# Output stage of the second convolution: deeper residual ring, final stores moved to the sync queue, and reordered late loads in the attention loop

A Trainium2 kernel in raw Bass, reviewed for correctness before it was run.

## The reference

~~~python
import numpy as np
import jax
import jax.numpy as jnp
def _softmax(x, axis=-1):
    return jax.nn.softmax(x, axis=axis)
def _gelu(x):
    return jax.nn.gelu(x, approximate=True)
def _silu(x):
    return jax.nn.silu(x)
def _sigmoid(x):
    return jax.nn.sigmoid(x)
def _layernorm(x, axis=-1, eps=1e-5):
    m = jnp.mean(x, axis=axis, keepdims=True)
    v = jnp.var(x, axis=axis, keepdims=True)
    return (x - m) / jnp.sqrt(v + eps)
def _scatter_add(tgt, idx, src, axis=0):
    return tgt.at[idx].add(src)
def _segment_sum(src, seg, n):
    return jax.ops.segment_sum(src, seg, n)
kernel_name = 'mk_adj_resnorm_d2_adj_512_d5411a'
def setup_inputs(seed: int = 0):
    np.random.seed(seed)
    _w = jnp.asarray
    def _rec_inputs():
        import jax
        import jax.numpy as jnp
        _gk = jax.random.key(seed)
        x = -0.0002928 + 1 * jax.random.normal(jax.random.fold_in(_gk, 1), (4096, 512), jnp.float32)
        _a = jax.random.bernoulli(jax.random.fold_in(_gk, 2), 0.00390625, (4096, 4096))
        _a = jnp.logical_or(_a, jnp.swapaxes(_a, -1, -2))
        _a = jnp.logical_or(_a, jnp.eye(4096, dtype=bool))
        _af = _a.astype(jnp.float32)
        _af = _af * jax.random.uniform(jax.random.fold_in(_gk, 3), (4096, 4096), jnp.float32, 0.05, 5.41998)
        adj = _af
        return x, adj
    x, adj = _rec_inputs()
    def _L0_gnn_setup():
        import jax, jax.numpy as jnp
        import numpy as np
        N = 8192
        D = 512
        key = jax.random.key(seed)
        ks = jax.random.split(key, 6)
        s = 1.0 / np.sqrt(D)
        return {'x': jax.random.normal(ks[0], (N, D), jnp.float32), 'spatial_encoding': jax.random.normal(ks[1], (N, N), jnp.float32), 'edge_encoding': jax.random.normal(ks[2], (N, N), jnp.float32), 'Wq': jax.random.normal(ks[3], (D, D), jnp.float32) * s, 'bq': jnp.zeros((D,), jnp.float32), 'Wk': jax.random.normal(ks[4], (D, D), jnp.float32) * s, 'bk': jnp.zeros((D,), jnp.float32), 'Wv': jax.random.normal(ks[5], (D, D), jnp.float32) * s, 'bv': jnp.zeros((D,), jnp.float32)}
    _L0_gnn_all = _L0_gnn_setup()
    _L0_gnn_in = {k: v for k, v in _L0_gnn_all.items() if k in ('Wq', 'bq', 'Wk', 'bk', 'Wv', 'bv', )}
    del _L0_gnn_all
    def _L1_gnn_setup():
        import jax, jax.numpy as jnp
        import numpy as np
        N, NFEAT, NHID = (10000, 512, 128)
        key = jax.random.key(seed)
        k_x, k_adj, k_w1, k_b1, k_w2, k_b2 = jax.random.split(key, 6)
        x = jax.random.normal(k_x, (N, NFEAT), dtype=jnp.float32)
        adj = jax.random.uniform(k_adj, (N, N), dtype=jnp.float32)
        s1 = 1.0 / np.sqrt(NHID)
        s2 = 1.0 / np.sqrt(NFEAT)
        W1 = jax.random.uniform(k_w1, (NFEAT, NHID), minval=-s1, maxval=s1, dtype=jnp.float32)
        b1 = jax.random.uniform(k_b1, (NHID,), minval=-s1, maxval=s1, dtype=jnp.float32)
        W2 = jax.random.uniform(k_w2, (NHID, NFEAT), minval=-s2, maxval=s2, dtype=jnp.float32)
        b2 = jax.random.uniform(k_b2, (NFEAT,), minval=-s2, maxval=s2, dtype=jnp.float32)
        return {'x': x, 'adj': adj, 'W1': W1, 'b1': b1, 'W2': W2, 'b2': b2}
    _L1_gnn_all = _L1_gnn_setup()
    _L1_gnn_in = {k: v for k, v in _L1_gnn_all.items() if k in ('W1', 'b1', 'W2', 'b2', )}
    del _L1_gnn_all
    return {
        "x": x,
        "adj": adj,
        "L0_gnn_Wq": _L0_gnn_in["Wq"],
        "L0_gnn_bq": _L0_gnn_in["bq"],
        "L0_gnn_Wk": _L0_gnn_in["Wk"],
        "L0_gnn_bk": _L0_gnn_in["bk"],
        "L0_gnn_Wv": _L0_gnn_in["Wv"],
        "L0_gnn_bv": _L0_gnn_in["bv"],
        "L1_gnn_W1": _L1_gnn_in["W1"],
        "L1_gnn_b1": _L1_gnn_in["b1"],
        "L1_gnn_W2": _L1_gnn_in["W2"],
        "L1_gnn_b2": _L1_gnn_in["b2"],
    }
def reference(x, adj, L0_gnn_Wq, L0_gnn_bq, L0_gnn_Wk, L0_gnn_bk, L0_gnn_Wv, L0_gnn_bv, L1_gnn_W1, L1_gnn_b1, L1_gnn_W2, L1_gnn_b2):
    import jax
    import jax.numpy as jnp
    def _L0_gnn_ref(x, spatial_encoding, edge_encoding, Wq, bq, Wk, bk, Wv, bv):
        import jax, jax.numpy as jnp
        import numpy as np
        N = 8192
        D = 512
        q = x @ Wq.T + bq
        k = x @ Wk.T + bk
        v = x @ Wv.T + bv
        scale = 1.0 / jnp.sqrt(jnp.asarray(q.shape[-1], q.dtype))
        a = q @ k.T * scale + spatial_encoding + edge_encoding
        attn = jax.nn.softmax(a, axis=-1)
        return attn @ v
    def _L1_gnn_ref(x, adj, W1, b1, W2, b2):
        import jax, jax.numpy as jnp
        import numpy as np
        N, NFEAT, NHID = (10000, 512, 128)
        h = jax.nn.relu(adj @ (x @ W1) + b1)
        out = adj @ (h @ W2) + b2
        return out
    x = _layernorm(x + _L0_gnn_ref(x, adj, adj, L0_gnn_Wq, L0_gnn_bq, L0_gnn_Wk, L0_gnn_bk, L0_gnn_Wv, L0_gnn_bv), axis=-1)
    x = _layernorm(x + _L1_gnn_ref(x, adj, L1_gnn_W1, L1_gnn_b1, L1_gnn_W2, L1_gnn_b2), axis=-1)
    return x
_drawn_inputs = setup_inputs
def setup_inputs(seed=0):
    import zlib
    import numpy as np
    out = dict(_drawn_inputs(seed))
    spreads = {'L0_gnn_bq': (0.0, 0.396), 'L0_gnn_bk': (0.0, 2.0), 'L0_gnn_bv': (0.0, 0.1)}
    factors = {'L1_gnn_b1': 23.096, 'L1_gnn_b2': 64.0}
    for name, (base, spread) in spreads.items():
        noise = np.random.default_rng([zlib.crc32(name.encode()), seed]).standard_normal(out[name].shape)
        drawn = base * np.exp(spread * noise) if base else spread * noise
        out[name] = jnp.asarray(drawn.astype(out[name].dtype))
    for name, factor in factors.items():
        out[name] = (out[name] * factor).astype(out[name].dtype)
    return out
~~~

## The kernel before

This version passed the check below.

Parts that the change does not touch are left out, as marked.

~~~python
import math
from contextlib import ExitStack
import concourse.bass as bass
from concourse import mybir
F32 = mybir.dt.float32
F16 = mybir.dt.float16
BF16 = mybir.dt.bfloat16
U32 = mybir.dt.uint32
ALU = mybir.AluOpType
ACT = mybir.ActivationFunctionType
AX = mybir.AxisListType.X
ALL_MAX = bass.bass_isa.ReduceOp.max
P = 128
N, D, F = 4096, 512, 128
KD = D // P
NT = N // P
BANK = 512
XG = 4
XS = 4
X_FIRST = 2
FIRST = XG * X_FIRST
SP_GROUPS = 4
KB = N // BANK
NS = NT * KB
RING = 10
AR = 13
S_BANKS = 4
V_BANKS = 4
PT = 3
EXP_LAG = 9
LO_LAG = 10
ADJ_LAG = 9
LAG = 12
AHEAD = 3
STATS_AT, NORM_AT, X1_AT, XT_AT, Y_AT, YOUT_AT, RES_AT = 4, 5, 6, 6, 3, 4, 5
GT_AT = 3
EPS = 1e-5
TOP = 2.0 ** 13
TINY = 2.0 ** -40
EXP_BITS = 0x7F800000
LOGIT = 0.5 / math.sqrt(D)
P_UP = 2.0 ** 12
X1_UP = 2.0 ** 10
Y_DOWN = 2.0 ** -18
Z_DOWN = 2.0 ** -13
CW = BANK
NC = N // CW
TW = CW // P
NB = 2 * KB
HALVES = NC * NB
UNITS = NC * KB
SLOTS = 15
Z_RING = 2
O_RING = 4
LAST = NC - 1
ORDER = [[LAST] + list(range(LAST)), [LAST] + list(range(LAST))[::-1]]
KEYS = [list(range(KB)), ORDER[0]]
TAIL = NS - KB
OUT_AT = 1
Z_LO_AT = 2
W2_MAX_AT, W2_SCALE_AT, W2_HI_AT, W2_LO_AT = NB + 8, NB + 11, NB + 12, NB + 14
END = 2 * HALVES - NB
PIECES = ((0, 2), (2, 1), (3, 1))
PIECE_OF = [p for p, (_, count) in enumerate(PIECES) for _ in range(count)]
END_AT = {(0, 2): 24, (0, 4): 25, (0, 5): 26, (0, 7): 27, (1, 3): 28, (1, 6): 29, (2, 3): 30}
H_AT, H_OUT_AT = 4, 5
X1_LAST = 8
X1_EARLY = 7
TAIL_BUFFERS = (2, 0, 1) * 2 + (2, 0) + (3, 1, 2, 0) * 2
Y_EARLY = 3
O_AT = (4, 7, 10, 13)
STATS_DELAY, NORM_DELAY, STORE_DELAY = 1, 5, 6
Y_LAST = (11, 14)
ADJ_AT = (1, 2, 4, 5, 7, 8, 10, 11)
Y_DRAM = NT - 4
def batch(t):
    return 0 if t < FIRST else 1
def x_tiles_at(t):
    if t < FIRST - 3:
        return [t + XS + 1] if t + XS + 1 < FIRST else []
    if t <= FIRST:
        return {FIRST - 3: [FIRST, FIRST + 1], FIRST - 2: [FIRST + 2], FIRST - 1: [FIRST + 3],
                FIRST: [FIRST + 4, FIRST + 5]}[t]
    return [t + XS + 1] if t + XS + 1 < NT else []
def unit_plan():
    loads, holds, slot_of = [], {}, {}
    free = [(0, slot) for slot in range(SLOTS)]
    for conv in range(2):
        for k, ic in enumerate(ORDER[conv]):
            for i, kb in enumerate(KEYS[conv]):
                n = (NC * conv + k) * KB + i
                if (ic, kb) not in slot_of:
                    after, slot = free.pop(0)
# ... lines 94 to 108 left out
def output_plan(delay):
# ... lines 110 to 112 left out
    return at
def output_tile(n):
    return TW * ORDER[1][n // TW] + n % TW
def output_rows(n):
    t = output_tile(n)
    return slice(P * t, P * (t + 1))
def gnn_program(nc, x, adj, wq, bq, wk, bk, wv, bv, w1, b1, w2, b2, out, x1_dram, g_dram, at_dram, y_dram):
    with ExitStack() as ctx:
        def sb(name, shape, dt):
            return ctx.enter_context(nc.sbuf_tensor(name, shape, dt))
        def sem(name):
            return ctx.enter_context(nc.semaphore(name))
# ... lines 125 to 175 left out
        v_hl = xv[:, :, :].bitcast(F16).rearrange("p t (two d) -> p t two d", two=2)
        psp = [tsp[:, i, :] for i in range(2)]
        p_places = psp + [gT[:, i, :] for i in range(2)]
        p_buffer, p_before = p_buffers()
        def p_split(e):
            return p_places[p_buffer[e]]
        asp = [tsp[:, 2 + i, :] for i in range(2)]
        pT = [tsp[:, 4 + i, :].rearrange("p (b n) -> p b n", n=P) for i in range(PT)]
        aT = [tsp[:, 7 + i, :] for i in range(2)]
        wq_raw, wk_raw, wv_raw = (adj_in[:, KD * i:KD * (i + 1), :] for i in range(3))
        w1_raw = adj_in[:, 12, :]
        wvT = flat(ring[:, 0:4, :]).bitcast(F16).rearrange("p (two k e) -> p two k e", two=2, k=KD)
        m_hl = flat(ring[:, 4:8, :]).bitcast(F16).rearrange("p (two k e) -> p two k e", two=2, k=KD)
        x_split = [ring[:, 8, :].bitcast(F16), ring[:, 9, :].bitcast(F16), x1s[:, :],
                   w1_hl[:, :, :].rearrange("p two n -> p (two n)")]
        g_out = [flat(tsp[:, 4 * i:4 * (i + 1), :]).rearrange("p (two k n) -> p two k n", two=2, k=KD) for i in range(2)]
        bv_row = x1T[:, :, :].rearrange("p b n -> p (b n)").bitcast(F32)
        c_row = xr[:, :]
        v_row = [tsp[:, 8, :].bitcast(F32), adj_in[:, 9, :]]
        g_row = [adj_in[:, 10 + i, :] for i in range(2)]
        unused = gT[:, 1, 0:D].bitcast(BF16)
        part_g, part_u = (tsp[:, 4 + i, :].bitcast(F32) for i in range(2))
        ones = tsp[:, 6, :].bitcast(F32)[:, 0:P]
        x_junk = tsp[:, 7, :].bitcast(mybir.dt.float8e4)
        y_hl = xT[:, 0:2, :, :, :].rearrange("p a b c n -> p (a b c n)").rearrange("p (t two f) -> p t two f", two=2, f=F)
        h_flat = flat(xv[:, 6 * TW:8 * TW, :]).bitcast(F16)
        h_hl = h_flat.rearrange("p (c two t f) -> p c two t f", c=NC, two=2, f=F)
        h_part = h_flat.rearrange("p (c two n) -> p c two n", c=NC, two=2)
        slots = [xT[:, 2 + i, :, :, :].rearrange("p b c n -> p (b c n)") for i in range(6)]
        slots += [flat(adj_in[:, 4 * i:4 * (i + 1), :]).bitcast(F16) for i in range(3)]
        slots += [flat(xv[:, TW * i:TW * (i + 1), :]).bitcast(F16) for i in range(6)]
        slots = [s.rearrange("p (r b n) -> p r b n", r=TW, n=P) for s in slots]
        assert len(slots) == SLOTS
        inv_h, inv_z = c_all, a_row
        ident = flat(junk[:, :, :]).bitcast(F32)[:, 0:P]
        hs = [ring[:, i, :] for i in range(2)]
        z_hl = [ring[:, 4 + i, :].bitcast(F16) for i in range(Z_RING)]
        w2_hl = ring[:, 8, :].bitcast(F16)
        w2_s, b2_row = ring[:, 6, :], ring[:, 7, :]
        o_row = [tsp[:, i, :].bitcast(F32) for i in range(O_RING)]
        x1_res = [tsp[:, O_RING + i, :].bitcast(F32) for i in range(O_RING)]
        bank = [ctx.enter_context(nc.psum_tensor(f"bank{i}", [P, BANK], F32)) for i in range(8)]
        m_bank = bank[0:4]
        v_bank = bank[4:4 + V_BANKS]
        wv_bank = bank[4:8]
        def queries_bank(n):
            return bank[n % 2] if n < NT - XG else bank[6 + n % 2]
        s_bank = bank[0:4]
        u_bank = bank[4:6]
        y_bank = bank[6]
        acc_bank = bank[0:2]
        o_bank = [bank[2], bank[3], bank[7]]
        end_bank = [bank[1], bank[4], bank[5]]
        at_bank = bank[2:4]
        ht_bank = bank[4:6]
        x1t_bank = bank[7]
# ... lines 232 to 241 left out
        d_ast = [sem(f"d_ast{i}") for i in range(2)]
        d_xr, d_x1, d_x1t = sem("d_xr"), sem("d_x1"), sem("d_x1t")
        d_y = [sem(f"d_y{i}") for i in range(2)]
        d_unit = [sem(f"d_unit{i}") for i in range(SLOTS)]
        d_res = [sem(f"d_res{i}") for i in range(O_RING)]
        d_out = [sem(f"d_out{i}") for i in range(O_RING)]
        p_wv, p_pre, p_v, p_g, p_qk, p_pv, p_y, p_adj, p_x1, p_unit, p_h, p_o, p_end = (
            sem("p_" + s) for s in "wv pre v g qk pv y adj x1 unit h o end".split())
        a_w2, v_w2, v_z, v_o = sem("a_w2"), sem("v_w2"), sem("v_z"), sem("v_o")
        a_bias, a_xs, a_wv, a_m, a_w1, a_xt, a_v, a_gf, a_g, a_sum_s, a_exp, a_p, a_ah, a_x1, a_y, a_hs, a_h, a_z, a_o = (
            sem("a_" + s) for s in "bias xs wv m w1 xt v gf g sum exp p ah x1 y hs h z o".split())
        v_st, v_part, v_sc, v_wv, v_gb, v_m, v_w1, v_sm, v_sx, v_xt, v_sv, v_sg, v_scales, v_c, v_vf, v_v, v_g = (
            sem("v_" + s) for s in "st part sc wv gb m w1 sm sx xt sv sg scales c vf v g".split())
        v_add, v_max, v_bias, v_rs, v_sa, v_p, v_al, v_r, v_var, v_x1, v_xl, v_y, v_sh, v_h, v_or, v_ovar, v_chain = (
            sem("v_" + s) for s in "add max bias rs sa p al r var x1 xl y sh h or ovar chain".split())
        g_ar, g_asum, g_rstd, g_res, g_norm, g_orstd, g_set, g_id = (
# ... lines 258 to 261 left out
        def _(sp):
# ... lines 263 to 319 left out
            load_gt(1)
            sp.dma_start(xr[:, :], x[0:P, :]).then_inc(d_xr, 16)
            sp.wait_ge(a_v, NT)
            sp.wait_ge(v_v, NT)
# ... lines 324 to 339 left out
            units_dram = at_dram.rearrange("(c r k) p n -> c k p r n", r=TW, k=KB)
            def load_y(kb):
                sp.wait_ge(p_qk, TAIL + 2)
                for i in range(2):
# ... lines 344 to 346 left out
            def load_first_unit(kb):
                if Y_EARLY <= kb < Y_DRAM // TW:
                    load_y(kb)
                if kb < 6:
                    sp.wait_ge(p_qk, TAIL + kb + 3)
                else:
                    sp.wait_ge(p_adj, 3 + 4 * (kb - 6))
                    sp.wait_ge(v_al, TAIL)
# ... lines 355 to 358 left out
            def load_unit(l):
# ... lines 360 to 362 left out
                elif slot == 8:
                    sp.wait_ge(p_adj, KB)
                    sp.wait_ge(v_al, TAIL)
                else:
                    sp.wait_ge(p_pv, TAIL + slot - 8)
                last = KB * (TW * ic + TW - 1) + kb
                sp.wait_ge(d_ast[last % 2], 16 * (last // 2 + 1))
                sp.dma_start(slots[slot].rearrange("p r b n -> p r (b n)"), units_dram[ic, kb]).then_inc(d_unit[slot], 16)
            def store_x1(j):
                sp.wait_ge(v_x1, j + 1)
                sp.dma_start(x1_dram[P * j:P * (j + 1), :], xr[:, :]).then_inc(d_x1, 16)
            def transpose_x1(j):
                sp.wait_ge(a_x1, j + 1)
                sp.wait_ge(v_xl, j + 1)
                if j >= 1:
                    sp.wait_ge(p_y, j)
                sp.dma_start_transpose(x1T[:, :, :], x1s[:, :]).then_inc(d_x1t, 16)
                if j + 1 < NT:
                    sp.wait_ge(d_x1, 16 * (j + 1))
                    sp.dma_start(xr[:, :], x[P * (j + 1):P * (j + 2), :]).then_inc(d_xr, 16)
            for s in range(NS + 1):
                r, kb = divmod(s, KB)
                e = s - LO_LAG
                if 0 <= e < NS:
                    transpose_p(e)
                if s == NS:
                    transpose_x1(NT - 3)
                    transpose_p(TAIL - 1)
                a = s - ADJ_LAG
                if 0 < a <= NS:
                    store_at(a - 1)
                if 0 <= a < TAIL:
                    transpose_adj(a)
                if s == 4:
                    store_g(NT // XG - 1)
                    for q in (10, 11):
                        load_adj(q)
                if 9 < s + AHEAD < NS and s + AHEAD >= 12:
                    q = s + AHEAD
                    if q == AR - 1:
                        sp.wait_ge(a_w1, 1)
                        sp.wait_ge(v_w1, 1)
                    if q >= AR:
                        sp.wait_ge(v_al, q - AR + 1)
                    load_adj(q)
                if 0 <= s - (NS - Y_EARLY) < Y_EARLY:
                    load_y(s - (NS - Y_EARLY))
                if kb == GT_AT and 1 <= r < NT - 1:
                    sp.wait_ge(p_qk, KB * r)
                    load_gt(r + 1)
                if s >= 2 * KB:
                    if kb == X1_AT:
                        store_x1(r - 2)
                    if kb == XT_AT + 1 and r < NT - 1:
                        transpose_x1(r - 2)
                if s >= 3 * KB and kb == RES_AT:
                    j = r - 3
                    if j < Y_DRAM:
                        sp.wait_ge(a_y, j + 1)
                        sp.wait_ge(v_y, j + 1)
                        sp.dma_start(y_dram[j], y_st[:, j % 2, :, :].rearrange("p two f -> p (two f)")).then_inc(d_y[j % 2], 16)
            for i in range(KB):
                transpose_p(TAIL + i)
                if i == 1:
                    store_at(TAIL - 1)
                if i == 3:
                    store_x1(NT - 2)
                if i == 6:
                    sp.wait_ge(p_x1, 1)
                    sp.wait_ge(d_x1, 16 * (NT - 1))
                    sp.dma_start(xr[:, :], x[P * (NT - 1):P * NT, :]).then_inc(d_xr, 16)
                if i % 2:
                    load_first_unit(i // 2)
            for kb in range(KB // 2, KB):
                load_first_unit(kb)
            for l in range(KB, KB + 2):
                load_unit(l)
            store_x1(NT - 1)
            sp.dma_start(w2_s, w2[:, :]).then_inc(d_late, 16)
            sp.dma_start(b2_row, b2.rearrange("(o d) -> o d", o=1).broadcast_to([P, D])).then_inc(d_late, 16)
            for l in range(KB + 2, len(loads)):
                load_unit(l)
        @block.tensor
        def _(pe):
            def product(dst, pairs):
                for i, (ah, al, bh, bl) in enumerate(pairs):
                    pe.matmul(dst, ah, bh, start=(i == 0), stop=False)
                    pe.matmul(dst, ah, bl, start=False, stop=False)
                    last = pe.matmul(dst, al, bh, start=False, stop=(i == len(pairs) - 1))
                return last
            def accumulate(dst, pairs):
                for i, (a, b) in enumerate(pairs):
                    last = pe.matmul(dst, a, b, start=(i == 0), stop=(i == len(pairs) - 1))
                return last
            def wv_transposes():
                pe.wait_ge(d_wv, 16)
                pe.wait_ge(g_id, 2)
                for j in range(KD):
# ... lines 461 to 569 left out
            def adj_transposes(kb):
                if kb == 0:
                    pe.wait_ge(g_id, 4)
                    pe.wait_ge(v_add, NS)
                if kb >= 2:
                    pe.wait_ge(v_al, TAIL + kb - 1)
# ... lines 576 to 593 left out
            def o_rows(n):
# ... lines 595 to 604 left out
                if n >= 3:
                    pe.wait_ge(v_or, n - 2)
                zh, zl = (z_hl[k % Z_RING][:, CW * part + P * i:CW * part + P * (i + 1)] for part in range(2))
                product(o_bank[n % 3][:, :], [(zh, zl, w2_hl[:, 0:D], w2_hl[:, D:2 * D])]).then_inc(p_o, 1)
            outputs = output_plan(0)
            for at in range(END):
# ... lines 611 to 632 left out
                if b == 0 and n > NC + 1:
                    pe.wait_ge(a_z, n - NC - 1)
                    pe.wait_ge(v_z, n - NC - 1)
                dst = acc_bank[n % 2][:, :].rearrange("p (i c) -> p i c", i=TW)
                for j in range(2 * half, 2 * half + 2):
# ... lines 638 to 648 left out
                for tile in outputs[at]:
                    o_rows(tile)
            pe.wait_ge(a_z, NC - 2)
            pe.wait_ge(v_z, NC - 2)
            for piece, (first, count) in enumerate(PIECES):
                dst = end_bank[piece][:, 0:P * count].rearrange("p (i c) -> p i c", i=count)
# ... lines 655 to 671 left out
        def _(act):
# ... lines 673 to 752 left out
            def exponentials(e):
# ... lines 754 to 766 left out
                elif before is None:
                    act.wait_ge(p_qk, TAIL if p_buffer[e] == 2 else NS)
                else:
                    act.wait_ge(d_pt[before % PT], 16 * (before // PT + 1))
# ... lines 771 to 787 left out
            def x1_hi(r):
# ... lines 789 to 791 left out
                else:
                    for i in range(XS):
                        act.wait_ge(d_xt[i], 16 * len(range(i, NT, XS)))
                act.activation(x1s[:, 0:D], xr[:, :], ACT.Copy, scale=X1_UP).then_inc(a_x1, 1)
            def last_x1_hi(r):
                act.wait_ge(p_x1, r - (NT - 3))
# ... lines 798 to 837 left out
            def h_out(c):
                if c == 0:
                    act.wait_ge(v_sh, 1)
                    act.wait_ge(v_p, NS)
                act.wait_ge(p_unit, NB * (c + 1))
                if c >= 2:
                    act.wait_ge(p_h, c - 1)
                for i in range(TW):
                    n = TW * ORDER[0][c] + i
                    act.activation(hs[c % 2][:, P * i:P * (i + 1)], acc_bank[c % 2][:, P * i:P * (i + 1)], ACT.Relu,
                                   bias=col["b1_s"], scale=inv_h[:, n:n + 1]).then_inc(a_hs, 1)
            def h_hi(c):
                act.wait_ge(p_h, c + 1)
                act.activation(h_part[:, c, 0, :], ht_bank[c % 2][:, :], ACT.Copy).then_inc(a_h, 1)
            def o_normalise(n):
                act.wait_ge(g_orstd, n + 1)
                i = n % O_RING
                o = o_row[i]
                act.activation(o, o, ACT.Identity, bias=shift[:, i:i + 1], scale=rstd[:, i:i + 1]).then_inc(a_o, 1)
            def load_residual(n):
                act.dma_start(x1_res[n % O_RING], x1_dram[output_rows(n), :]).then_inc(d_res[n % O_RING], 16)
            def store_output(n):
                act.wait_ge(a_o, n + 1)
                act.dma_start(out[output_rows(n), :], o_row[n % O_RING]).then_inc(d_out[n % O_RING], 16)
                if n + O_RING < NT:
                    act.wait_ge(v_or, n + 1)
                    load_residual(n + O_RING)
            def z_out(n):
                act.wait_ge(p_unit, NB * (NC + n + 1))
                if n >= Z_RING:
                    act.wait_ge(p_o, TW * (n - Z_RING + 1))
                act.activation(z_hl[n % Z_RING][:, 0:CW], acc_bank[n % 2][:, :], ACT.Copy, scale=Z_DOWN).then_inc(a_z, 1)
            def z_end(piece):
                act.wait_ge(p_end, piece + 1)
                if piece == 0:
                    act.wait_ge(p_o, TW * (NC - Z_RING))
                first, count = PIECES[piece]
                act.activation(z_hl[(NC - 1) % Z_RING][:, P * first:P * (first + count)], end_bank[piece][:, 0:P * count],
                               ACT.Copy, scale=Z_DOWN).then_inc(a_z, 1)
            normed, stored = output_plan(NORM_DELAY), output_plan(STORE_DELAY)
            for at in range(END):
                n, b = divmod(at, NB)
                conv, k = divmod(n, NC)
                if at == 5:
                    y_hi(NT - 1)
                if n >= 1 and b == OUT_AT:
                    if n <= NC:
                        h_out(n - 1)
                    else:
                        z_out(n - NC - 1)
                if 1 <= n <= NC and b == H_OUT_AT:
                    h_hi(n - 1)
                if at == W2_HI_AT:
                    act.wait_ge(v_w2, 2)
                    act.activation(w2_hl[:, 0:D], w2_s, ACT.Identity, scale=col["s_w2"]).then_inc(a_w2, 1)
                if conv == 1 and k == 0 and b == NB // 2:
                    act.wait_ge(d_x1, 16 * NT)
                    act.wait_ge(p_pv, NS)
                    for i in range(2):
                        act.wait_ge(d_ast[i], 16 * TAIL // 2)
                        act.wait_ge(d_at[i], 16 * TAIL // 2)
                    for tile in range(O_RING):
                        load_residual(tile)
                for tile in normed[at]:
                    o_normalise(tile)
                for tile in stored[at]:
                    store_output(tile)
            def finish(tile):
                o_normalise(tile)
                store_output(tile)
            for tile in range(NT - 2 * TW):
                if any(tile in stored[at] for at in range(END, 2 * HALVES)):
                    if any(tile in normed[at] for at in range(END, 2 * HALVES)):
                        o_normalise(tile)
                    store_output(tile)
                if tile == NT - 2 * TW - 2:
                    z_out(NC - 2)
            finish(24)
            finish(25)
            z_end(0)
            finish(26)
            finish(27)
            z_end(1)
            finish(28)
            finish(29)
            z_end(2)
            finish(30)
            act.wait_ge(v_o, 1)
            act.dma_start(out[output_rows(NT - 1), :], o_row[(NT - 1) % O_RING]).then_inc(d_out[(NT - 1) % O_RING], 16)
            for i in range(O_RING):
                act.wait_ge(d_out[i], 16 * (NT // O_RING))
        @block.vector
        def _(dve):
            chained = [0]
            def link(ins):
                chained[0] += 1
                ins.then_inc(v_chain, 1)
                dve.wait_ge(v_chain, chained[0])
            def abs_max(dst, src):
                return dve.tensor_reduce(dst, src, AX, ALU.max, apply_absolute_value=True)
            def power(dst, src):
                link(dve.tensor_scalar(dst, src, TINY, None, ALU.max))
                link(dve.tensor_scalar(dst.bitcast(U32), dst.bitcast(U32), EXP_BITS, None, ALU.bitwise_and))
            def scale_of(dst, power_of):
                link(dve.reciprocal(dst, power_of))
                return dve.tensor_scalar(dst, dst, TOP, None, ALU.mult)
            def minus_hi(dst, src, scale, hi):
                return dve.scalar_tensor_tensor(dst, src, scale, hi, ALU.mult, ALU.subtract)
            def partial(dst, rows, weight, e):
                if e == 0:
                    link(dve.tensor_scalar(dst, rows[:, 0, :], weight[:, 0:1], None, ALU.mult))
                elif e < KD - 1:
                    link(dve.scalar_tensor_tensor(dst, rows[:, e, :], weight[:, e:e + 1], dst, ALU.mult, ALU.add))
                else:
                    dve.scalar_tensor_tensor(dst, rows[:, e, :], weight[:, e:e + 1], dst, ALU.mult, ALU.add).then_inc(v_part, 1)
            def second_half_sum():
                dve.wait_ge(d_x[1], 16)
                link(dve.tensor_reduce(x_sum[:, 2:3], flat(xv[:, XG + XG // 2:2 * XG, :]), AX, ALU.add,
                                       apply_absolute_value=True))
            def wv_lo(k):
# ... lines 958 to 985 left out
            def v_full(t):
# ... lines 987 to 989 left out
                dve.scalar_tensor_tensor(v_row[t % 2], v_bank[t % V_BANKS][:, :], col[f"k_v{batch(t)}"], bv_row,
                                         ALU.mult, ALU.add).then_inc(v_vf, 1)
            def v_lo(t):
                dve.wait_ge(a_v, t + 1)
# ... lines 994 to 1012 left out
            link(dve.tensor_tensor(bqk[:, :], bq_c[:, :], bk_c[:, :], ALU.mult))
            dve.tensor_reduce(col["c0p"], bqk[:, :], AX, ALU.add).then_inc(v_part, 1)
            dve.wait_ge(v_sc, 1)
            wv_lo(0)
# ... lines 1017 to 1043 left out
            def query_bias(t):
                dve.wait_ge(d_x[t // XG], 16)
                dve.tensor_tensor_reduce(unused, xv[:, t, :], c_row, 1.0, 0.0, ALU.mult, ALU.add, c_all[:, t:t + 1]).then_inc(v_c, 1)
            xt_lo(XS)
            dve.wait_ge(a_bias, 1)
# ... lines 1049 to 1091 left out
            def add_adj(s):
# ... lines 1093 to 1097 left out
                dve.scalar_tensor_tensor(t, s_bank[s % S_BANKS][:, :], col[f"k_l{batch(s // KB)}{batch(TW * (s % KB))}"], adj_in[:, s % AR, :],
                                         ALU.mult, ALU.add).then_inc(v_add, 1)
            def row_max(s):
                r, kb = divmod(s, KB)
                dve.wait_ge(v_add, s + 1)
                if kb == 0 and r >= 2:
                    dve.wait_ge(v_bias, r - 1)
                dve.tensor_reduce(r_max[:, r % 2, kb:kb + 1], ring[:, s % RING, :], AX, ALU.max).then_inc(v_max, 1)
            def exp_bias(r):
                dve.wait_ge(v_max, KB * (r + 1))
# ... lines 1108 to 1113 left out
            def adj_sum(r):
                dve.wait_ge(a_sum_s, KB * (r + 1))
                dve.tensor_reduce(a_row[:, r:r + 1], a_sum[:, r % 2, :], AX, ALU.add).then_inc(v_rs, 1)
            def adj_scale(r):
                dve.wait_ge(g_asum, r + 1)
# ... lines 1119 to 1121 left out
            def p_lo(e):
                dve.wait_ge(a_p, e + 1)
                minus_hi(p_split(e)[:, BANK:2 * BANK], ring[:, e % RING, :], col[f"p_up{batch(TW * (e % KB))}"], p_split(e)[:, 0:BANK]).then_inc(v_p, 1)
            def adj_lo(a):
                r = a // KB
# ... lines 1127 to 1133 left out
            def attention_rows(r):
                dve.wait_ge(p_pv, KB * (r + 1))
                dve.wait_ge(a_exp, KB * (r + 1))
                dve.wait_ge(d_xr, 16 * (r + 1))
                link(dve.tensor_reduce(col["u0"], r_sum[:, r % 2, :], AX, ALU.add))
                link(dve.reciprocal(col["u1"], col["u0"]))
                link(dve.tensor_scalar(col["u0"], col["u1"], col["k_u"], None, ALU.mult))
                dve.scalar_tensor_tensor(xr[:, :], u_bank[r % 2][:, :], col["u0"], xr[:, :], ALU.mult, ALU.add).then_inc(v_r, 1)
                dve.wait_ge(v_r, r + 1)
                link(dve.bn_stats(bn[:, :], xr[:, :]))
                link(dve.bn_aggr(mv[:, 0, :], bn[:, :]))
                dve.tensor_scalar(veps[:, 0:1], mv[:, 0, 1:2], EPS, None, ALU.add).then_inc(v_var, 1)
            def normalise(r):
                dve.wait_ge(g_rstd, r + 1)
                dve.tensor_scalar(xr[:, :], xr[:, :], mv[:, 0, 0:1], rstd[:, 0:1], ALU.subtract, ALU.mult).then_inc(v_x1, 1)
            def x1_lo(r):
                dve.wait_ge(a_x1, r + 1)
                minus_hi(x1s[:, D:2 * D], xr[:, :], X1_UP, x1s[:, 0:D]).then_inc(v_xl, 1)
            def last_x1_lo(r):
                dve.wait_ge(a_x1, r + 1)
# ... lines 1154 to 1209 left out
                    last_x1_lo(NT - 2)
            for kb in range(KB // 2, KB):
                last_adj_lo(kb)
            conv_scales()
            y_lo(NT - 2)
            attention_rows(NT - 1)
            normalise(NT - 1)
            last_x1_lo(NT - 1)
            def o_stats(n):
                i = n % O_RING
                o = o_row[i]
                dve.wait_ge(p_o, n + 1)
                dve.wait_ge(g_res, n + 1)
                if n >= O_RING:
                    dve.wait_ge(d_out[n % O_RING], 16 * (n // O_RING))
                dve.scalar_tensor_tensor(o, o_bank[n % 3][:, :], inv_o[:, output_tile(n):output_tile(n) + 1], x1_res[n % O_RING],
                                         ALU.mult, ALU.add).then_inc(v_or, 1)
                dve.wait_ge(v_or, n + 1)
                link(dve.bn_stats(bn[:, :], o))
                if n >= O_RING:
                    dve.wait_ge(g_orstd, n - O_RING + 1)
                link(dve.bn_aggr(mv[:, i, :], bn[:, :]))
                dve.tensor_scalar(veps[:, i:i + 1], mv[:, i, 1:2], EPS, None, ALU.add).then_inc(v_ovar, 1)
            def h_lo(c):
                dve.wait_ge(a_h, c + 1)
                dve.tensor_tensor(h_part[:, c, 1, :], ht_bank[c % 2][:, :], h_part[:, c, 0, :], ALU.subtract).then_inc(v_h, 1)
            def z_lo(n):
                dve.wait_ge(a_z, n + 1)
                minus_hi(z_hl[n % Z_RING][:, CW:2 * CW], acc_bank[n % 2][:, :], Z_DOWN, z_hl[n % Z_RING][:, 0:CW]).then_inc(v_z, 1)
            def z_end_lo(piece):
                first, count = PIECES[piece]
                z = z_hl[(NC - 1) % Z_RING]
                dve.wait_ge(a_z, NC + piece)
                minus_hi(z[:, CW + P * first:CW + P * (first + count)], end_bank[piece][:, 0:P * count], Z_DOWN,
                         z[:, P * first:P * (first + count)]).then_inc(v_z, 1)
            measured = output_plan(STATS_DELAY)
            for at in range(END):
                n, b = divmod(at, NB)
                if at == 5:
                    y_lo(NT - 1)
                if 1 <= n <= NC and b == H_OUT_AT:
                    h_lo(n - 1)
                if at == W2_MAX_AT:
                    dve.wait_ge(d_late, 32)
                    abs_max(col["st_w2"], w2_s).then_inc(v_w2, 1)
                if at == W2_SCALE_AT:
                    dve.wait_ge(g_ar, 6)
                    power(col["e_w2"], col["mx_w2"])
                    scale_of(col["s_w2"], col["e_w2"]).then_inc(v_w2, 1)
                    dve.wait_ge(v_w2, 2)
                    link(dve.tensor_scalar(inv_o[:, :], inv_z[:, :], col["e_w2"], 1 / (TOP * Z_DOWN), ALU.mult, ALU.mult))
                if at == W2_LO_AT:
                    dve.wait_ge(a_w2, 1)
                    minus_hi(w2_hl[:, D:2 * D], w2_s, col["s_w2"], w2_hl[:, 0:D]).then_inc(v_w2, 1)
# ... lines 1264 to 1280 left out
            dve.wait_ge(g_orstd, NT)
            dve.tensor_scalar(o_row[i], o_row[i], mv[:, i, 0:1], rstd[:, i:i + 1], ALU.subtract, ALU.mult).then_inc(v_o, 1)
        @block.gpsimd
        def _(pool):
# ... lines 1285 to 1302 left out
            pool.partition_all_reduce(col["mx_w1"], col["st_w1"], P, ALL_MAX).then_inc(g_ar, 1)
            pool.wait_ge(g_set, 2)
            for s in range(KB - 1, NS + 2 * KB):
                r, kb = divmod(s, KB)
                if kb == KB - 1 and r < NT:
                    pool.wait_ge(v_rs, r + 1)
                    pool.partition_all_reduce(a_all[:, r:r + 1], a_row[:, r:r + 1], P, ALL_MAX).then_inc(g_asum, 1)
                if s >= 2 * KB and kb == STATS_AT:
                    pool.wait_ge(v_var, r - 1)
                    pool.tensor_tensor(rstd[:, 0:1], veps[:, 0:1], col["minus_half"], ALU.pow).then_inc(g_rstd, 1)
                if s == NS:
                    pool.wait_ge(a_sum_s, NS)
                    identity(1)
            def residual(n):
                pool.wait_ge(d_res[n % O_RING], 16 * (n // O_RING + 1))
                pool.tensor_tensor(x1_res[n % O_RING], x1_res[n % O_RING], b2_row, ALU.add).then_inc(g_res, 1)
            pool.wait_ge(v_w2, 1)
            pool.partition_all_reduce(col["mx_w2"], col["st_w2"], P, ALL_MAX).then_inc(g_ar, 1)
            pool.wait_ge(d_late, 32)
            for n in range(3):
                residual(n)
            for n in range(NT - 1):
                i = n % O_RING
                pool.wait_ge(v_ovar, n + 1)
                if n >= O_RING:
                    pool.wait_ge(a_o, n - O_RING + 1)
                pool.tensor_tensor(minus_mean[:, i:i + 1], mv[:, i, 0:1], col["minus_one"], ALU.mult).then_inc(g_norm, 1)
                pool.tensor_tensor(rstd[:, i:i + 1], veps[:, i:i + 1], col["minus_half"], ALU.pow).then_inc(g_norm, 1)
                pool.wait_ge(g_norm, 2 * (n + 1))
                pool.tensor_tensor(shift[:, i:i + 1], minus_mean[:, i:i + 1], rstd[:, i:i + 1], ALU.mult).then_inc(g_orstd, 1)
                if n + 3 < NT:
                    residual(n + 3)
            i = (NT - 1) % O_RING
            pool.wait_ge(v_ovar, NT)
            pool.wait_ge(a_o, NT - O_RING)
            pool.tensor_tensor(rstd[:, i:i + 1], veps[:, i:i + 1], col["minus_half"], ALU.pow).then_inc(g_orstd, 1)
_INPUTS = ["x", "adj", "L0_gnn_Wq", "L0_gnn_bq", "L0_gnn_Wk", "L0_gnn_bk", "L0_gnn_Wv", "L0_gnn_bv",
           "L1_gnn_W1", "L1_gnn_b1", "L1_gnn_W2", "L1_gnn_b2"]
def kernel(**inputs):
    import numpy as np
    import concourse.bacc as bacc
    from concourse.bass_utils import run_bass_kernel_spmd
    nc = bacc.Bacc("TRN2", target_bir_lowering=False, num_devices=1)
    arrays = {f"in_{name}": np.ascontiguousarray(inputs[name]) for name in _INPUTS}
    args = [nc.dram_tensor(name, a.shape, mybir.dt.from_np(a.dtype), kind="ExternalInput").ap() for name, a in arrays.items()]
    out = nc.dram_tensor("out", (N, D), F32, kind="ExternalOutput").ap()
    x1_dram = nc.dram_tensor("x1_dram", (N, D), F32, kind="Internal").ap()
    g_dram = nc.dram_tensor("g_dram", (NT, P, 2 * KD * P), F16, kind="Internal").ap()
    at_dram = nc.dram_tensor("at_dram", (NS, P, 2 * BANK), F16, kind="Internal").ap()
    y_dram = nc.dram_tensor("y_dram", (NT, P, 2 * F), F16, kind="Internal").ap()
    gnn_program(nc, *args, out, x1_dram, g_dram, at_dram, y_dram)
    return run_bass_kernel_spmd(nc, [arrays], core_ids=[0]).results[0]["out"]
~~~

## The change

The change deepens residual prefetch in the output stage from four buffers to eight by adding the free `tsp` slot and three free `ring` rows, so that `x1_res` loads run five tiles ahead of the store. The stores and remaining residual loads of the last eight tiles move to the sync queue, leaving the scalar engine only normalisation and the Z evacuations there. In the attention loop, the reload of `xr` becomes its own helper, and at the last step it and one early Y load are issued after the pending P transpose.

~~~diff
--- before.py
+++ after.py
@@ -51,8 +51,10 @@
 UNITS = NC * KB
 SLOTS = 15
 Z_RING = 2
 O_RING = 4
+R_RING = 8
+ENDS = NT - 2 * TW
 LAST = NC - 1
 ORDER = [[LAST] + list(range(LAST)), [LAST] + list(range(LAST))[::-1]]
 KEYS = [list(range(KB)), ORDER[0]]
 TAIL = NS - KB
@@ -212,9 +214,9 @@
         z_hl = [ring[:, 4 + i, :].bitcast(F16) for i in range(Z_RING)]
         w2_hl = ring[:, 8, :].bitcast(F16)
         w2_s, b2_row = ring[:, 6, :], ring[:, 7, :]
         o_row = [tsp[:, i, :].bitcast(F32) for i in range(O_RING)]
-        x1_res = [tsp[:, O_RING + i, :].bitcast(F32) for i in range(O_RING)]
+        x1_res = [tsp[:, O_RING + i, :].bitcast(F32) for i in range(5)] + [ring[:, i, :] for i in (2, 3, 9)]
         bank = [ctx.enter_context(nc.psum_tensor(f"bank{i}", [P, BANK], F32)) for i in range(8)]
         m_bank = bank[0:4]
         v_bank = bank[4:4 + V_BANKS]
         wv_bank = bank[4:8]
@@ -376,19 +378,21 @@
                 sp.wait_ge(v_xl, j + 1)
                 if j >= 1:
                     sp.wait_ge(p_y, j)
                 sp.dma_start_transpose(x1T[:, :, :], x1s[:, :]).then_inc(d_x1t, 16)
-                if j + 1 < NT:
-                    sp.wait_ge(d_x1, 16 * (j + 1))
-                    sp.dma_start(xr[:, :], x[P * (j + 1):P * (j + 2), :]).then_inc(d_xr, 16)
+            def load_xr(j):
+                sp.wait_ge(d_x1, 16 * j)
+                sp.dma_start(xr[:, :], x[P * j:P * (j + 1), :]).then_inc(d_xr, 16)
             for s in range(NS + 1):
                 r, kb = divmod(s, KB)
                 e = s - LO_LAG
                 if 0 <= e < NS:
                     transpose_p(e)
                 if s == NS:
                     transpose_x1(NT - 3)
                     transpose_p(TAIL - 1)
+                    load_xr(NT - 2)
+                    load_y(Y_EARLY - 1)
                 a = s - ADJ_LAG
                 if 0 < a <= NS:
                     store_at(a - 1)
                 if 0 <= a < TAIL:
@@ -404,9 +408,9 @@
                         sp.wait_ge(v_w1, 1)
                     if q >= AR:
                         sp.wait_ge(v_al, q - AR + 1)
                     load_adj(q)
-                if 0 <= s - (NS - Y_EARLY) < Y_EARLY:
+                if 0 <= s - (NS - Y_EARLY) < Y_EARLY - 1:
                     load_y(s - (NS - Y_EARLY))
                 if kb == GT_AT and 1 <= r < NT - 1:
                     sp.wait_ge(p_qk, KB * r)
                     load_gt(r + 1)
@@ -414,8 +418,9 @@
                     if kb == X1_AT:
                         store_x1(r - 2)
                     if kb == XT_AT + 1 and r < NT - 1:
                         transpose_x1(r - 2)
+                        load_xr(r - 1)
                 if s >= 3 * KB and kb == RES_AT:
                     j = r - 3
                     if j < Y_DRAM:
                         sp.wait_ge(a_y, j + 1)
@@ -428,10 +433,9 @@
                 if i == 3:
                     store_x1(NT - 2)
                 if i == 6:
                     sp.wait_ge(p_x1, 1)
-                    sp.wait_ge(d_x1, 16 * (NT - 1))
-                    sp.dma_start(xr[:, :], x[P * (NT - 1):P * NT, :]).then_inc(d_xr, 16)
+                    load_xr(NT - 1)
                 if i % 2:
                     load_first_unit(i // 2)
             for kb in range(KB // 2, KB):
                 load_first_unit(kb)
@@ -441,8 +445,20 @@
             sp.dma_start(w2_s, w2[:, :]).then_inc(d_late, 16)
             sp.dma_start(b2_row, b2.rearrange("(o d) -> o d", o=1).broadcast_to([P, D])).then_inc(d_late, 16)
             for l in range(KB + 2, len(loads)):
                 load_unit(l)
+            for n in range(ENDS, NT):
+                if n < NT - 1:
+                    sp.wait_ge(a_o, n + 1)
+                else:
+                    sp.wait_ge(v_o, 1)
+                sp.dma_start(out[output_rows(n), :], o_row[n % O_RING]).then_inc(d_out[n % O_RING], 16)
+                if n + 5 < NT:
+                    sp.wait_ge(v_or, n - 2)
+                    sp.wait_ge(g_res, n + 2)
+                    sp.dma_start(x1_res[(n + 5) % R_RING], x1_dram[output_rows(n + 5), :]).then_inc(d_res[(n + 5) % O_RING], 16)
+            for i in range(O_RING):
+                sp.wait_ge(d_out[i], 16 * (NT // O_RING))
         @block.tensor
         def _(pe):
             def product(dst, pairs):
                 for i, (ah, al, bh, bl) in enumerate(pairs):
@@ -854,15 +870,19 @@
                 i = n % O_RING
                 o = o_row[i]
                 act.activation(o, o, ACT.Identity, bias=shift[:, i:i + 1], scale=rstd[:, i:i + 1]).then_inc(a_o, 1)
             def load_residual(n):
-                act.dma_start(x1_res[n % O_RING], x1_dram[output_rows(n), :]).then_inc(d_res[n % O_RING], 16)
+                act.dma_start(x1_res[n % R_RING], x1_dram[output_rows(n), :]).then_inc(d_res[n % O_RING], 16)
             def store_output(n):
                 act.wait_ge(a_o, n + 1)
                 act.dma_start(out[output_rows(n), :], o_row[n % O_RING]).then_inc(d_out[n % O_RING], 16)
-                if n + O_RING < NT:
-                    act.wait_ge(v_or, n + 1)
-                    load_residual(n + O_RING)
+                if n == 0:
+                    act.wait_ge(g_res, 1)
+                    load_residual(O_RING)
+                act.wait_ge(g_res, n + 2)
+                if n >= 3:
+                    act.wait_ge(v_or, n - 2)
+                load_residual(n + 5)
             def z_out(n):
                 act.wait_ge(p_unit, NB * (NC + n + 1))
                 if n >= Z_RING:
                     act.wait_ge(p_o, TW * (n - Z_RING + 1))
@@ -901,32 +921,18 @@
                 for tile in normed[at]:
                     o_normalise(tile)
                 for tile in stored[at]:
                     store_output(tile)
-            def finish(tile):
-                o_normalise(tile)
-                store_output(tile)
-            for tile in range(NT - 2 * TW):
-                if any(tile in stored[at] for at in range(END, 2 * HALVES)):
-                    if any(tile in normed[at] for at in range(END, 2 * HALVES)):
-                        o_normalise(tile)
-                    store_output(tile)
-                if tile == NT - 2 * TW - 2:
-                    z_out(NC - 2)
-            finish(24)
-            finish(25)
+            o_normalise(24)
+            o_normalise(25)
             z_end(0)
-            finish(26)
-            finish(27)
+            o_normalise(26)
+            o_normalise(27)
+            o_normalise(28)
             z_end(1)
-            finish(28)
-            finish(29)
+            o_normalise(29)
             z_end(2)
-            finish(30)
-            act.wait_ge(v_o, 1)
-            act.dma_start(out[output_rows(NT - 1), :], o_row[(NT - 1) % O_RING]).then_inc(d_out[(NT - 1) % O_RING], 16)
-            for i in range(O_RING):
-                act.wait_ge(d_out[i], 16 * (NT // O_RING))
+            o_normalise(30)
         @block.vector
         def _(dve):
             chained = [0]
             def link(ins):
@@ -1221,9 +1227,9 @@
                 dve.wait_ge(p_o, n + 1)
                 dve.wait_ge(g_res, n + 1)
                 if n >= O_RING:
                     dve.wait_ge(d_out[n % O_RING], 16 * (n // O_RING))
-                dve.scalar_tensor_tensor(o, o_bank[n % 3][:, :], inv_o[:, output_tile(n):output_tile(n) + 1], x1_res[n % O_RING],
+                dve.scalar_tensor_tensor(o, o_bank[n % 3][:, :], inv_o[:, output_tile(n):output_tile(n) + 1], x1_res[n % R_RING],
                                          ALU.mult, ALU.add).then_inc(v_or, 1)
                 dve.wait_ge(v_or, n + 1)
                 link(dve.bn_stats(bn[:, :], o))
                 if n >= O_RING:
@@ -1314,13 +1320,13 @@
                     pool.wait_ge(a_sum_s, NS)
                     identity(1)
             def residual(n):
                 pool.wait_ge(d_res[n % O_RING], 16 * (n // O_RING + 1))
-                pool.tensor_tensor(x1_res[n % O_RING], x1_res[n % O_RING], b2_row, ALU.add).then_inc(g_res, 1)
+                pool.tensor_tensor(x1_res[n % R_RING], x1_res[n % R_RING], b2_row, ALU.add).then_inc(g_res, 1)
             pool.wait_ge(v_w2, 1)
             pool.partition_all_reduce(col["mx_w2"], col["st_w2"], P, ALL_MAX).then_inc(g_ar, 1)
             pool.wait_ge(d_late, 32)
-            for n in range(3):
+            for n in range(O_RING):
                 residual(n)
             for n in range(NT - 1):
                 i = n % O_RING
                 pool.wait_ge(v_ovar, n + 1)
@@ -1329,10 +1335,10 @@
                 pool.tensor_tensor(minus_mean[:, i:i + 1], mv[:, i, 0:1], col["minus_one"], ALU.mult).then_inc(g_norm, 1)
                 pool.tensor_tensor(rstd[:, i:i + 1], veps[:, i:i + 1], col["minus_half"], ALU.pow).then_inc(g_norm, 1)
                 pool.wait_ge(g_norm, 2 * (n + 1))
                 pool.tensor_tensor(shift[:, i:i + 1], minus_mean[:, i:i + 1], rstd[:, i:i + 1], ALU.mult).then_inc(g_orstd, 1)
-                if n + 3 < NT:
-                    residual(n + 3)
+                if n + O_RING < NT:
+                    residual(n + O_RING)
             i = (NT - 1) % O_RING
             pool.wait_ge(v_ovar, NT)
             pool.wait_ge(a_o, NT - O_RING)
             pool.tensor_tensor(rstd[:, i:i + 1], veps[:, i:i + 1], col["minus_half"], ALU.pow).then_inc(g_orstd, 1)
~~~

## The check

The check is the build for the chip, then a run in the instruction-level simulator with its race detector on. The run must end, and the outputs must be finite and agree with the reference within bounds. The ways it can end:

A. it passes
B. a data race: two accesses to the same memory (SBUF, PSUM or DRAM) that nothing orders, a PSUM bank conflict among them
C. a semaphore race: a wait that different increments can meet, or an increment or clear that is not ordered with a wait and can change what the wait sees
D. deadlock or hang: instructions wait on each other for ever, whether the build finds the cycle, the simulator stops, or the run times out
E. NaN or inf turns up in an output or on the way
F. wrong values: finite, but they differ from the reference by more than the check allows
G. a read of memory that was never written or still holds another tile's data, or an access out of bounds
H. the build refuses the kernel: no space, an operand or instruction that the hardware rules do not allow, or a check of the builder such as low-precision accumulation
I. the chip stops the program with an error

## The review, before the run

**Residual ring, storage.** `x1_res` now covers `tsp` 4..8 and `ring` 2, 3, 9.
- `hs` holds ring 0-1, `z_hl` 4-5, `w2_s` 6, `b2_row` 7 and `w2_hl` 8, so rows 2, 3 and 9 are free in this phase.
- Their last logits are s = 252, 253 and 249. ACT passes `act.wait_ge(v_p, NS)` in `h_out(0)` before any residual load.
- `tsp[:, 8]` is `aT[1]`. ACT waits for `d_ast` and `d_at` at `16 * TAIL // 2` before the first load. Safe on the lines shown.

**Residual ring, reuse.** `store_output(n)` loads m = n+5 into slot m % 8.
- The previous reader is `o_stats(m-8)`, which raises `v_or` to m-7 = n-2, exactly the value awaited.
- `d_res` still has four semaphores. Loads m and m-4 share one, but `g_res >= n+2` means `residual(m-4)` has already consumed load m-4, so two loads never race on one count.
- The first extra load, m = 4, waits for `g_res >= 1`. The sync copies use the same values: n = 24 loads 29, with `v_or` 22 and `g_res` 26. Safe.

**xr and Y loads.** `load_xr(r - 1)` waits for `d_x1 >= 16*(r-1)`, the same count as the old code with j = r-2. At s = NS, `load_xr(NT - 2)` matches the load that followed `transpose_x1(NT-3)`. `load_y(2)` moves one step later and keeps its own waits. Safe.

**The ACT tail: least trust.** Here NB = 16, HALVES = 128 and END = 240. In the main loop n = at // 16 reaches 14, so `z_out(n - NC - 1)` covers chunks 0..5 only. Chunk 6 was evacuated by `z_out(NC - 2)` inside the removed `for tile in range(NT - 2 * TW)` loop. No replacement appears on ACT or anywhere else in the diff.

Count `a_z`: six increments from the main loop, then `z_end(0)` would give the seventh. `z_lo(6)` on DVE needs `dve.wait_ge(a_z, n + 1)` = 7, and tiles 24..27 on PE need both halves of that chunk. ACT goes straight to `o_normalise(24)`, which waits for `g_orstd >= 25`. That needs Pool iteration 24, hence `v_ovar` 25, `o_stats(24)`, `p_o` 25 and chunk 6 of Z. The only remaining `a_z` increments, the three `z_end` calls, sit after this wait on ACT. The cycle is closed.

**Second break from the same deletion.** The removed loop also finished tiles whose slot lies in `range(END, 2 * HALVES)`. The body of `output_plan` is not shown. From `O_AT`, tiles 22 and 23 are issued at 234 and 237. Their stores, six later, fall at 240 and 243, and tile 23 is normalised at 242. None of these is below 240, and the sync loop begins at `ENDS` = 24.
- `o_normalise(23)`, both stores and residual loads 27 and 28 are therefore lost.
- Pool at n = 23 calls `residual(27)`, which waits for `d_res[3] >= 112`. Loads 3, 7, ..., 23 supply only 96.
- `o_stats(26)` needs `d_out[2] >= 96`, which includes tile 22's store.
- Sync waits for `a_o >= 25`, while ACT stops at 23.

**Earlier deadlock candidates.** `residual(n+4)` needs load n+4 from `store_output(n-1)` (load 4 from `store_output(0)`), which ACT reaches without that residual. The steady state advances.

**Numerics, shapes, dtypes.** The new buffers are [128, 512] fp32 like the old ones, and the arithmetic is unchanged. No early race, NaN or build refusal is visible ahead of the stall. If the stall did not exist, rows of tiles 22 and 23 would never be written.

Chances: A 2%, B 2%, C 1%, D 92%, E 0.5%, F 1%, G 1%, H 0.4%, I 0.1%.

Forecast: D

## The result

The version deadlocked.

~~~text
DeadlockException: Deadlock detected!
simulate(): machine quiescent with 9 timeline(s) still parked — deadlock:
  core 0 I-14024: parked on SemWait { wait: SyncWait { sync_type: semaphore, id: 206, ant_name: Some("a_z"), wait_mode: sem_ge_imm, wait_value: Some(7), wait_reg: None }, receive_overhead_ns: 12 }
  core 0 I-17562: parked on SemWait { wait: SyncWait { sync_type: semaphore, id: 247, ant_name: Some("g_orstd"), wait_mode: sem_ge_imm, wait_value: Some(25), wait_reg: None }, receive_overhead_ns: 8 }
  core 0 I-17564: parked on DeviceAcquire { device: Engine { engine: Activation, component: WAIT_STAGE }, role: OTHER, parts: DeviceParts { mask: 65535, mode: 0 } }
  core 0 I-17566: parked on DeviceAcquire { device: Engine { engine: Activation, component: WAIT_STAGE }, role: OTHER, parts: DeviceParts { mask: 65535, mode: 0 } }
  core 0 I-22338: parked on SemWait { wait: SyncWait { sync_type: semaphore, id: 206, ant_name: Some("a_z"), wait_mode: sem_ge_imm, wait_value: Some(7), wait_reg: None }, receive_overhead_ns: 7 }
  core 0 I-22341: parked on DeviceAcquire { device: Engine { engine: DVE, component: WAIT_STAGE }, role: OTHER, parts: DeviceParts { mask: 65535, mode: 0 } }
  core 0 I-22788: parked on SemWait { wait: SyncWait { sync_type: semaphore, id: 167, ant_name: Some("d_res3"), wait_mode: sem_ge_imm, wait_value: Some(112), wait_reg: None }, receive_overhead_ns: 35 }
  core 0 I-22790: parked on DeviceAcquire { device: Engine { engine: Pool, component: WAIT_STAGE }, role: OTHER, parts: DeviceParts { mask: 65535, mode: 0 } }
  core 0 I-4020: parked on SemWait { wait: SyncWait { sync_type: semaphore, id: 207, ant_name: Some("a_o"), wait_mode: sem_ge_imm, wait_value: Some(25), wait_reg: None }, receive_overhead_ns: 0 }
  Core 0: SP waits for ACT, ACT waits for PL, PL waits for SP.
  Core 0: SP is stuck at I-4020 (DMACopy, kernel.py:454): a_o (Sem207) is 23 and must be >= 25. ACT I-17562 (Activation, kernel.py:872) would add 1, but ACT is stuck at it; 6 more instructions would add to it.
  Core 0: ACT is stuck at I-17562 (Activation, kernel.py:872): g_orstd (Sem247) is 24 and must be >= 25. PL I-22794 (TensorTensor, kernel.py:1338) would add 1, but comes 4 instructions after I-22788, where PL is stuck; 7 more instructions would add to it.
  Core 0: PL is stuck at I-22788 (TensorTensor, kernel.py:1324): d_res3 (Sem167) is 96 and must be >= 112. SP I-4033 (DMACopy, kernel.py:458) would add 16, but comes 8 instructions after I-4020, where SP is stuck.
[cut]
~~~

## The repair

A later version passed the same check. Against the failing version:

~~~diff
--- before.py
+++ after.py
@@ -916,18 +916,25 @@
                     for i in range(2):
                         act.wait_ge(d_ast[i], 16 * TAIL // 2)
                         act.wait_ge(d_at[i], 16 * TAIL // 2)
                     for tile in range(O_RING):
                         load_residual(tile)
                 for tile in normed[at]:
                     o_normalise(tile)
                 for tile in stored[at]:
                     store_output(tile)
+            for tile in range(NT - 2 * TW):
+                if any(tile in stored[at] for at in range(END, 2 * HALVES)):
+                    if any(tile in normed[at] for at in range(END, 2 * HALVES)):
+                        o_normalise(tile)
+                    store_output(tile)
+                if tile == NT - 2 * TW - 2:
+                    z_out(NC - 2)
             o_normalise(24)
             o_normalise(25)
             z_end(0)
             o_normalise(26)
             o_normalise(27)
             o_normalise(28)
             z_end(1)
             o_normalise(29)
             z_end(2)
~~~

## Why

**The fault.** The change deleted a loop on ACT that did more than finish late tiles. `for tile in range(NT - 2 * TW):` ran after the `for at in range(END):` loop and did three things:
- it called `store_output` for tiles below 24 whose store slot lies at `END` or later;
- it called `o_normalise` first where the normalise slot also lies there;
- at tile 22 it called `z_out(NC - 2)`.

Only the stores of tiles 24 to 31, residual loads 29 to 31 and the closing `d_out` waits moved to SP, whose loop starts at `ENDS = NT - 2 * TW`. The calls of the deleted loop went nowhere.

**Which tiles.** With NB = 16 and END = 240, chunk 5 of the second product places its tiles at 224 plus `O_AT`, so tiles 22 and 23 fall at 234 and 237. Tile 22 is normalised at 239, inside the loop, but stored at 240. Tile 23 is normalised at 242 and stored at 243. Lost are `o_normalise(23)`, both stores, and residual loads 27 and 28, which those stores issue. `output_plan` is left out above, but the printed counts agree: `a_o` is 23 (tiles 0 to 22), and `d_res3` is 96 (loads 3, 7, 11, 15, 19, 23).

**The printed cycle, in code order.**
- Pool's trip n = 23 raises `g_orstd` to 24, then calls `residual(27)`, which waits for 16 * (27 // 4 + 1) = 112. The 25th `g_orstd` comes after that, in trip 24.
- ACT has left its main loop and waits in `o_normalise(24)` for `g_orstd` 25. Every later `a_o` increment comes after it.
- SP waits at its first trip, n = 24, for `a_o` 25. Its loads come after that wait.

So SP waits for ACT, ACT for Pool, and Pool for SP. The tool's last edge rests on the count alone. The load meant to satisfy Pool was load 27 on ACT, which no longer exists. The only increments left on `d_res[3]` come from SP's load 31, issued at n = 26.

The shortage would remain without the cycle. ACT has seven increments of `a_o` left, so it would end at 30, while SP's trip n = 30 needs 31.

**A second break from the same deletion.** The main loop calls `z_out(0)` to `z_out(5)`, six increments of `a_z`. The remaining ones are the `z_end` calls, behind `o_normalise(24)` and `o_normalise(25)`. Two instructions are parked on `a_z` at 7. One has DVE's WAIT_STAGE entry right behind it and fits `z_lo(6)`; the other fits PE's use of that chunk, whose waits are left out. Tile 24 needs that chunk before `o_stats(24)` can raise `v_ovar` to 25, which Pool's trip 24 needs.

**The repair.** It puts the seven deleted lines back unchanged, before `o_normalise(24)`.
- `store_output(22)` issues load 27, so `d_res[3]` reaches 112.
- `z_out(6)` gives the seventh `a_z`.
- `o_normalise(23)` gives the 24th `a_o`.
- `store_output(23)` stores tile 23 and issues load 28.

This is a cure: the missing rows are written and no wait was loosened. `R_RING`, the wider `x1_res`, `load_xr`, the later `load_y`, the SP tail and the moved `z_end(1)` are all unchanged in the version that passed, so they did not cause the failure.

**Not settled.** The value of `a_z` is not printed and the message is cut. By the counts, either loss alone would stall: without load 27 `d_res[3]` stays at 96, and without `z_out(6)` tile 24 never gets its Z. Neither half was restored alone (not run).

## On a chip

It would hang there too: the waits on `d_res[3]`, `g_orstd` and `a_o` close a cycle whatever the timing, since every increment left on the three sits at or behind one of those waits. This rests on the code and on the Trainium skill's page "Debugging Trainium Hangs", which lists unsatisfiable semaphore waits as a cause of kernel hangs; nothing was run on a chip.

## The review in hindsight

The review was right, and the forecast was D. The deciding step was to ask what the removed loop did besides finishing the last tiles: "Chunk 6 was evacuated by `z_out(NC - 2)` inside the removed `for tile in range(NT - 2 * TW)` loop."

It then counted the slots of tiles 22 and 23 against END. That gave the numbers the tool later printed: `d_res[3]` at 96 against 112, and `a_o` at 23 against 25.

It led with the `a_z` chain through Pool's iteration 24. In the run Pool parked earlier in its code, at `residual(27)` in trip 23, which the review listed as the second break. Both come from the same deletion, and the instructions parked on `a_z` at 7 bear out the first. The parts it called safe, the residual ring and the moved loads, stayed unchanged in the version that passed.

## What to carry to other kernels

When a change moves work from one engine's queue to another, list every call in the deleted block and find where each now runs, including calls for indices outside the moved range. Where a software-pipelined loop ends before its delayed stages do, compute which indices fall past the end and check that some drain code still issues them. Then count each semaphore's remaining increments against the largest wait on it. A holder that the tool names may only be the last increment left in the program, not the one the wait was written for.
